# A change to a kernel

A Trainium2 kernel in raw Bass. Each change is traced through the code before it is run; then its result is given, and at the end why.

## The inputs

The reference program's inputs, by name, type and shape:

~~~text
L0_attn_x: float32 [4, 1024, 256]
L0_attn_wq: float32 [256, 256]
L0_attn_wk: float32 [256, 256]
L0_attn_wv: float32 [256, 256]
L0_attn_wo: float32 [256, 256]
L0_ffn_router_w: float32 [256, 8]
L0_ffn_router_b: float32 [8]
L0_ffn_w1: float32 [8, 256, 1024]
L0_ffn_b1: float32 [8, 1024]
L0_ffn_w2: float32 [8, 1024, 256]
L0_ffn_b2: float32 [8, 256]
L0_c: float32 [4, 256]
L0_wmod: float32 [256, 1536]
~~~

## The kernel

This version passes the check below. Parts that the changes do not touch are left out, as marked.

~~~python
from contextlib import ExitStack
import concourse.bass as bass
from concourse import mybir
ALU = mybir.AluOpType
ACT = mybir.ActivationFunctionType
AX = mybir.AxisListType
F32 = mybir.dt.float32
BF16 = mybir.dt.bfloat16
I32 = mybir.dt.int32
U32 = mybir.dt.uint32
P = 128
B, T, D = 4, 1024, 256
N = B * T
NT = T // P
NTALL = N // P
KD = D // P
NH, HD = 16, 16
HG = 4
NG = NH // HG
TOPK = 64
E, DFF, CAP = 8, 1024, 512
FO = DFF // P
CC = CAP // P
ROW = D + E
BIG = 1.0e30
TAKEN = -3.0e38
EPS = 1e-5
def build_kernel(nc, x, wq, wk, wv, wo, router_w, router_b, w1, b1, w2, b2, c, wmod, out):
    with ExitStack() as ctx:
        def sb(name, shape, dt=F32):
            return ctx.enter_context(nc.sbuf_tensor(name, shape, dt))
        def sem(name):
            return ctx.enter_context(nc.semaphore(name))
        out_rows = out.rearrange("b t d -> (b t) d")
        h_table = nc.dram_tensor("h_table", [N, ROW], F32, kind="Internal").ap()
        gb_table = nc.dram_tensor("gb_table", [B, D], F32, kind="Internal").ap()
        ps = ctx.enter_context(nc.psum_tensor("ps", [P, 8, 512], F32))
# ... lines 38 to 58 left out
        def sba(name, shape, dt=F32):
            return att.enter_context(nc.sbuf_tensor(name, shape, dt))
# ... lines 61 to 76 left out
        def sf(name, shape, dt=F32):
            return fst.enter_context(nc.sbuf_tensor(name, shape, dt))
        PB = 4
# ... lines 80 to 99 left out
        o_t = sf("o_t", [P, KD, T])
        qk = sf("qk", [P, NT, 2 * NH, HD])
        vv = sf("vv", [P, 2, NT, NH, HD + 1])
        k_st = sf("k_st", [P, 2, NT, HG, 2, HD])
        q_st = sf("q_st", [P, 2, NT, HG, 2, HD])
        o_tok = sf("o_tok", [P, NT, NH, HD])
        mx = sf("mx", [P, T], BF16)
        qm = sf("qm", [P, 2, T], BF16)
        over = sf("over", [P, P], BF16)
        k_not = sf("k_not", [P, T], BF16)
        minus1 = sf("minus1", [P, 1], BF16)
        left = sf("left", [P, T], BF16)
        kd = sf("kd", [P, 2, T])
        ks = sf("ks", [P, 2, P])
        qx = sf("qx", [P, 2, T])
# ... lines 115 to 131 left out
        carry = sf("carry", [P, 1])
# ... lines 133 to 151 left out
        back = sf("back", [P, P], BF16)
        part_r = sf("part_r", [P, P])
        partner = sf("partner", [P, P], BF16)
        kinds = sf("kinds", [P, P], BF16)
        TINY = 1e-30
        FAR = 2.0 ** 60
        f_const, f_ones = sem("f_const"), sem("f_ones")
        f_x, f_xr, f_xfree = (sem(n) for n in ("f_x", "f_xr", "f_xfree"))
        f_var, f_rstd, f_xhat, f_hT, f_yev, f_one, f_keep, f_cnt = (sem(n) for n in (
            "f_var", "f_rstd", "f_xhat", "f_hT", "f_yev", "f_one", "f_keep", "f_cnt"))
        f_full = [sem(f"f_full{i}") for i in range(3)]
        f_free = [sem(f"f_free{i}") for i in range(3)]
        f_mfull, f_mfree, f_stage = sem("f_mfull"), sem("f_mfree"), sem("f_stage")
        f_kp, f_cnr, f_uq, f_wk, f_pv, f_O, f_osb = (sem(n) for n in (
            "f_kp", "f_cnr", "f_uq", "f_wk", "f_pv", "f_O", "f_osb"))
# ... lines 167 to 174 left out
        UNITS = (((1, 128, 384), (3, 384, 128)), ((0, 0, 512),), ((2, 256, 256), (6, 768, 256)), ((4, 512, 512),),
                 ((0, 512, 512),), ((1, 512, 512),), ((2, 512, 512),), ((3, 512, 512),), ((5, 640, 384), (7, 896, 128)))
        NU = len(UNITS)
        GA = B * NG
        FIRST = (1, 4)
        ring_at, m_at, pv_at = {}, {}, {}
        def buf(u):
            q = ring_at[u] % 3
            return ps[:, 2 * q:2 * q + 2, :]
        def full_of(u):
            return f_full[ring_at[u] % 3], ring_at[u] // 3 + 1
        def free_of(u):
            return f_free[ring_at[u] % 3], ring_at[u] // 3 + 1
        def heads(g):
            return slice(HG * g, HG * g + HG)
        def p_of(gi, u):
            return p_buf[:, (NU * gi + u) % PB]
        def y_of(b, t):
            if b == 0 and t % 2:
                return y_abs2, y_val2, y_one2[:, :, :]
            return y_abs1[:, :, :], y_val1[:, :, :], y_one1[:, :, :]
        def h_of(b, half):
            return h_t2 if b == 0 and half else h_t[:, :, :]
        LAST = B - 1
        def norm_group(b):
            return 1 if b == LAST - 1 else 3
        def halves(b):
            return ((0,), (1,)) if b == LAST else ((0, 1),)
        def tiles_of(hs):
            return range(4 * hs[0], 4 * hs[-1] + 4)
        def y_turn(b, t):
            i = NT * b + t
            return i if b else i - 1
        def staged(kind, n):
            if n == 0:
                return 1 + (kind[0] == "Q") + 2 * int(kind[1])
            return 2 * n + 3 + (kind[0] == "Q")
        with nc.Block() as blk:
            @blk.tensor
            def _(pe):
                def begin(u):
                    i = ring_at[u] = len(ring_at)
                    if i >= 3:
                        pe.wait_ge(f_free[i % 3], i // 3)
                def m_begin(k):
                    i = m_at[k] = len(m_at)
                    if i:
                        pe.wait_ge(f_mfree, i)
                def m_drained(k):
                    pe.wait_ge(f_mfree, m_at[k] + 1)
                def turn_c():
                    m_begin(("C",))
                    pe.wait_ge(s_const, 1)
                    pe.wait_ge(f_csig, 1)
                    for k in range(KD):
                        m = pe.transpose(ps[:, 7, k * B:(k + 1) * B], c_sig[:, k * P:(k + 1) * P], ident[0:B, 0:B])
                    m.then_inc(f_mfull, 1)
                def mod_cols(o, lo, hi):
                    for m6 in range(lo * KD, hi * KD):
                        for k in range(KD):
                            m = pe.matmul(o[:, (m6 - lo * KD) * B:(m6 - lo * KD + 1) * B], wmod_sb[:, k, m6 * P:(m6 + 1) * P],
                                          c_t[:, k, :], start=k == 0, stop=k == KD - 1)
                    return m
                def first_mod():
                    m_begin(("M01",))
                    pe.wait_ge(s_mload, 16)
                    pe.wait_ge(f_ct, 1)
                    mod_cols(ps[:, 7, :], 0, 2).then_inc(f_mfull, 1)
                def other_mod():
                    u = ("MT",)
                    begin(u)
                    pe.wait_ge(s_mload2, 16)
                    mod_cols(buf(u)[:, 0, :], 2, 6).then_inc(full_of(u)[0], 1)
                def mod_as_rows():
                    u = ("MR",)
                    begin(u)
                    for bank, lo, n in ((0, 3 * D, 2 * D), (1, 5 * D, D)):
                        for k in range(KD):
                            m = pe.matmul(buf(u)[0:B, bank, 0:n], c_t[:, k, :], wmod_sb[:, k, lo:lo + n],
                                          start=k == 0, stop=k == KD - 1)
                    m.then_inc(full_of(u)[0], 1)
# ... lines 256 to 295 left out
                def zero_rank(n):
                    m_begin(("G", n))
                    pe.wait_ge(f_cnr, n + 1)
                    o = ps[:, 7, 0:P]
                    pe.matmul(o, partner[:, :], left[:, 0:P], start=True, stop=False)
                    pe.matmul(o, kinds[:, :], k_not[:, 0:P], start=False, stop=False)
                    pe.matmul(o, identb[:, :], back[:, :], start=False, stop=True).then_inc(f_mfull, 1)
                def own_key(n):
                    m_begin(("D", n))
                    pe.wait_ge(f_kp, n + 1 if n == 0 else n + 2)
                    for h in range(HG):
                        m = pe.matmul(ps[:, 7, h * P:(h + 1) * P], k_one[:, h, :], kb[:, :], start=True, stop=True)
                    m.then_inc(f_mfull, 1)
                def lost(n):
                    m_begin(("W", n))
                    pe.wait_ge(f_uq, n + 1 if n == 0 else n + 2)
                    for h in range(HG):
                        o = ps[:, 7, h * P:(h + 1) * P]
                        pe.matmul(o, lw[:, h, :], upto[:, :], start=True, stop=False)
                        m = pe.matmul(o, k_opp[:, h, :], q_has[:, :], start=False, stop=True)
                    m.then_inc(f_mfull, 1)
                def scores(gi, u):
                    par = gi % 2
                    if u == 0:
                        pe.wait_ge(f_kp, gi + 1 if gi == 0 else gi + 2)
                        pe.wait_ge(f_uq, gi + 1 if gi == 0 else gi + 2)
                    if gi == 0 and u == 2:
                        mod_as_rows()
                        pe.wait_ge(f_kp, 2)
                        pe.wait_ge(f_uq, 2)
                    for a in range(2):
                        begin(("S", gi, u, a))
                    lo = 0
                    for i, t0, w in UNITS[u]:
                        diag = t0 == P * i
                        last = (i, t0, w) == UNITS[u][-1]
                        for h in range(HG):
                            r = slice(32 * h, 32 * h + 32)
                            o = buf(("S", gi, u, h // 2))[:, h % 2, lo:lo + w]
                            key = ks[r, par, :] if i == 0 else kd[r, par, P * i:P * i + P]
                            pe.matmul(o, key, qx[r, par, t0:t0 + w], start=True, stop=False)
                        for h in range(HG):
                            r = slice(32 * h, 32 * h + 32)
                            o = buf(("S", gi, u, h // 2))[:, h % 2, lo:lo + w]
                            m = pe.matmul(o, over[r, :], qm[r, par, t0:t0 + w], start=False, stop=not diag)
                            if h % 2 and last and not diag:
                                m.then_inc(full_of(("S", gi, u, h // 2))[0], 1)
                        for h in range(HG * diag):
                            o = buf(("S", gi, u, h // 2))[:, h % 2, lo:lo + P]
                            m = pe.matmul(o, identb[:, :], late[:, :], start=False, stop=True)
                            if h % 2 and last:
                                m.then_inc(full_of(("S", gi, u, h // 2))[0], 1)
                        lo += w
                def chosen(gi, c, a):
# ... lines 350 to 357 left out
                    if c == 0:
                        for h in (2 * a, 2 * a + 1):
                            m = pe.matmul(buf(u)[:, h % 2, 0:P], take[:, :], neg_in[:, h, :], start=False, stop=True)
                    m.then_inc(full_of(u)[0], 1)
                def values(gi, u, i, c, lo, t0, w, first=False):
                    o = t0 - 512 * c
                    for h in range(HG):
                        m = pe.matmul(ps[32 * h:32 * h + HD + 1, 6, o:o + w], vv[:, (gi // NG) % 2, i, HG * (gi % NG) + h, :],
                                      p_of(gi, u)[:, h, lo:lo + w], start=first, stop=False, skip_group_check=True)
                    return m
                def pv(gi, u):
                    c = 0 if u < 3 else 1
                    for a in range(2):
                        if u in FIRST:
                            pe.wait_ge(*free_of(("Z", gi, c, a)))
                        else:
                            pe.wait_ge(*free_of(("S", gi, u, a)))
                    if gi == 0 and u == 0:
                        pe.wait_ge(f_n0, 1)
                    if u in (0, 3) and 2 * gi + c:
                        pe.wait_ge(f_osb, 2 * gi + c)
                    if u == 0:
                        values(gi, 0, 1, 0, 0, 128, 384, first=True)
                        m = values(gi, 0, 3, 0, 384, 384, 128)
                    elif u == 1:
                        values(gi, 1, 0, 0, 0, 0, 128)
                        m = values(gi, 1, 0, 0, 128, 128, 384)
                    elif u == 2:
                        m = values(gi, 2, 2, 0, 0, 256, 256)
                    elif u == 8:
                        values(gi, 8, 5, 1, 0, 640, 384)
                        m = values(gi, 8, 7, 1, 384, 896, 128)
                    else:
                        m = values(gi, u, UNITS[u][0][0], 1, 0, 512, 512, first=u == 3)
                    if u == 2:
                        pe.drain().then_inc(f_O, 1)
                        return
                    m.then_inc(f_pv, 1)
                    pv_at[gi, u] = len(pv_at) + 1
                    if u == 8:
                        pe.drain().then_inc(f_O, 1)
                def pv_late(gi):
                    values(gi, 2, 6, 1, 256, 768, 256).then_inc(f_pv, 1)
                    pv_at[gi, 2] = len(pv_at) + 1
                def turn_back(gi, c):
                    m_begin(("O", gi, c))
                    pe.wait_ge(f_osb, 2 * gi + c + 1)
                    for q in range(4):
                        m = pe.transpose(ps[:, 7, q * P:(q + 1) * P], o_sb[:, q * P:(q + 1) * P], ident[:, :])
                    m.then_inc(f_mfull, 1)
                def weights_o(b):
                    m_begin(("WO", b))
                    pe.wait_ge(f_woga, b + 1)
                    for k in range(KD):
                        for h in range(KD):
                            m = pe.transpose(ps[:, 7, k * D + h * P:k * D + (h + 1) * P], wo_ga[:, h, k * P:(k + 1) * P], ident[:, :])
                    m.then_inc(f_mfull, 1)
                def spread_mod(b):
                    m_begin(("BC", b))
                    pe.matmul(ps[:, 7, :], pick_b[:, :], mod_rows[:, 0:2 * D], start=True, stop=True).then_inc(f_mfull, 1)
                def turn_o(b, half):
                    u = ("OT", b, half)
                    begin(u)
                    pe.wait_ge(f_otok, 2 * b + half + 1)
                    for t in range(4 * half, 4 * half + 4):
                        for k in range(KD):
                            m = pe.transpose(buf(u)[:, k, (t % 4) * P:(t % 4 + 1) * P],
                                             o_tok[:, t].rearrange("p h d -> p (h d)")[:, k * P:(k + 1) * P], ident[:, :])
                    m.then_inc(full_of(u)[0], 1)
                def project_o(b, half):
                    u = ("P", b, half)
# ... lines 429 to 453 left out
                def flags():
                    m_begin(("F",))
                    pe.wait_ge(f_good, 1)
                    pe.matmul(ps[0:1, 7, 0:5], ones_f[:, 0:1], good[:, :], start=True, stop=True).then_inc(f_mfull, 1)
# ... lines 458 to 572 left out
                def load_x(b, half):
                    if b or half:
                        sp.wait_ge(f_xfree, 2 * b + half)
                    sp.dma_start(x_in[:, :, :], x_v[b, :, 4 * half:4 * half + 4]).then_inc(f_x, 16)
                def load_res(b):
                    if b:
                        sp.wait_ge(f_hout, 16 * b)
                    sp.dma_start(xr[:, :, 0:D], x_v[b]).then_inc(f_xr, 16)
                def store(b):
                    sp.wait_ge(f_x2, b + 1)
                    sp.dma_start(out_v[b], xr[:, :, 0:D]).then_inc(f_out, 16)
                def store_h(b):
                    sp.wait_ge(f_pr, b + 1)
                    sp.dma_start(h_v[b], xr[:, :, :]).then_inc(f_hout, 16)
# ... lines 587 to 624 left out
            def _(pool):
                def first_rstd(b, half):
                    ts = slice(4 * half, 4 * half + 4)
                    pool.wait_ge(f_var, 2 * b + half + 1)
                    pool.tensor_tensor(rstd[:, ts], var_e[:, ts], half_neg[:, ts], ALU.pow)
                    pool.drain().then_inc(f_rstd, 1)
                def second_rstd(b, hs):
                    ts = slice(4 * hs[0], 4 * hs[-1] + 4)
                    pool.wait_ge(f_var2, b + 1 + (b == LAST) * hs[-1])
                    pool.tensor_tensor(rstd2[:, ts], var_e2[:, ts], half_neg[:, ts], ALU.pow)
                    pool.drain().then_inc(f_rstd2, 1)
                def keep(b, t):
                    pool.wait_ge(f_one, NT * b + t + 1)
                    pool.wait_ge(*free_of(("Y", b, t)))
                    if b and t == 0:
                        pool.wait_ge(f_stage, 2 * NG * b + 2)
                    y_abs, y_val, y_one = y_of(b, t)
                    pool.tensor_tensor(qk[:, t], y_val[:, 0:2 * NH], y_one[:, 0:2 * NH], ALU.mult)
                    pool.tensor_tensor(vv[:, b % 2, t, :, 0:HD], y_val[:, 2 * NH:3 * NH], y_one[:, 2 * NH:3 * NH], ALU.mult)
                    pool.drain().then_inc(f_keep, 1)
# ... lines 645 to 656 left out
                          allow_small_or_imprecise_dtypes=True)
                pool.iota(p_col[:, :], [[0, 1]], base=0, channel_multiplier=1,
                          allow_small_or_imprecise_dtypes=True)
                pool.iota(tile_no[:, :], [[P, NTALL]], base=0, channel_multiplier=0,
                          allow_small_or_imprecise_dtypes=True)
                pool.memset(late[:, :], 0.0)
                pool.memset(over[:, :], -(1.0 + 2.0 ** -7))
                pool.memset(upto[:, :], 1.0)
                pool.memset(tie[:, :], 0.0)
                pool.memset(part_r[:, :], 0.0)
                pool.memset(y_hi[:, :], 0.0)
                pool.memset(y_lo[:, :], 1.0)
                pool.memset(y_most[:, :], 0.0)
# ... lines 670 to 682 left out
                for h in range(HG):
# ... lines 684 to 686 left out
                    pool.affine_select(part_r[:, lo:lo + HD], part_r[:, lo:lo + HD], [[-1, HD]],
                                       ALU.not_equal, 1.0, base=-lo - HD, channel_multiplier=1)
                pool.drain().then_inc(f_const, 1)
                first_rstd(0, 1)
                for t in range(NT):
                    keep(0, t)
                for k in range(15):
                    for m in range(3):
                        pool.memset(bit_u[:, k, m:m + 1], (m + 1) << (28 - 2 * k))
                    pool.memset(bit_f[:, k:k + 1], float(1 << (28 - 2 * k)))
                pool.wait_ge(s_const, 2)
                pool.affine_select(before_e[:, :], same_e[:, :], [[1, P]], ALU.is_gt, 0.0, base=0,
                                   channel_multiplier=-1)
                for b in range(B):
                    if b + 1 < B:
                        first_rstd(b + 1, 0)
                    if b:
                        second_rstd(b - 1, (0, 1))
                    if b + 1 < B:
                        for t in range(2):
                            keep(b + 1, t)
                        first_rstd(b + 1, 1)
                        for t in range(2, NT):
                            keep(b + 1, t)
                for hs in halves(LAST):
                    second_rstd(LAST, hs)
            @blk.scalar
            def _(act):
                def take_w(i):
                    act.wait_ge(*full_of(("WT", i)))
                    for w in ((0, 1), (2,))[i]:
                        act.activation(w_t[:, :, w * D:(w + 1) * D],
                                       buf(("WT", i))[:, w % 2, :].rearrange("p (k d) -> p k d", k=KD), ACT.Copy).then_inc(f_wt, 1)
                    act.drain().then_inc(free_of(("WT", i))[0], 1)
                def take_mod_cols():
                    act.wait_ge(*full_of(("MT",)))
                    act.activation(mod_t[:, 2:6, :, :], buf(("MT",))[:, 0, 0:4 * KD * B].rearrange(
                        "p (j k b) -> p j k b", j=4, k=KD), ACT.Copy).then_inc(free_of(("MT",))[0], 1)
                def take_mod_rows():
                    act.wait_ge(*full_of(("MR",)))
                    act.activation(mod_rows[:, 0:2 * D], buf(("MR",))[0:B, 0, :], ACT.Copy)
                    act.activation(g_row, buf(("MR",))[0:B, 1, 0:D], ACT.Copy).then_inc(free_of(("MR",))[0], 1)
                    act.drain().then_inc(f_mraw, 1)
                def stage_half(half):
                    act.wait_ge(f_keep, 4 * half + 4)
                    ts = slice(4 * half, 4 * half + 4)
                    for dst, lo in ((k_st, NH), (q_st, 0)):
                        for s in range(2):
                            m = act.activation(dst[:, 0, ts, :, s, :], qk[:, ts, lo:lo + HG, :], ACT.Copy)
                        m.then_inc(f_stage, 1)
# ... lines 737 to 747 left out
                def count_kept(b, t):
                    i = NT * b + t
                    act.wait_ge(f_one, i + 1)
                    y_abs, y_val, y_one = y_of(b, t)
                    act.activation(y_abs.rearrange("p h d -> p (h d)"), y_one.rearrange("p j d -> p (j d)"),
                                   ACT.Copy, accum_out=y_cnt[:, t:t + 1])
                    act.drain().then_inc(f_cnt, 1)
                def stage(n):
                    b, g = divmod(n, NG)
                    act.wait_ge(f_keep, NT * (b + 1))
                    for dst, lo in ((k_st, NH), (q_st, 0)):
                        for s in range(2):
                            m = act.activation(dst[:, n % 2, :, :, s, :], qk[:, :, lo + HG * g:lo + HG * g + HG, :], ACT.Copy)
                        m.then_inc(f_stage, 1)
                def rows(kind, n):
                    act.wait_ge(f_mfull, m_at[kind, n] + 1)
                    lo = 512 * int(kind[1])
                    if kind == "K0":
                        act.activation(ks[:, n % 2, :], ps[:, 7, 0:P], ACT.Identity, scale=sgn[:, :])
                    out_r = kd[:, n % 2, lo:lo + 512] if kind[0] == "K" else qx[:, n % 2, lo:lo + 512]
                    act.activation(out_r, ps[:, 7, :], ACT.Relu, scale=sgn[:, :]).then_inc(f_mfree, 1)
# ... lines 769 to 776 left out
                def out_bank(gi, c):
                    i = 2 * gi + c
                    act.wait_ge(f_O, i + 1)
                    if i:
                        act.wait_ge(f_mfull, m_at["O", (i - 1) // 2, (i - 1) % 2] + 1)
                    act.activation(o_sb[:, :], ps[:, 6, :], ACT.Copy).then_inc(f_osb, 1)
                def evict_t(kind, b, half):
                    u = (kind, b, half)
                    act.wait_ge(*full_of(u))
                    act.activation(o_t[:, :, 512 * half:512 * half + 512], buf(u), ACT.Copy).then_inc(free_of(u)[0], 1)
                def router_exp(b, hs):
                    ts = slice(4 * hs[0], 4 * hs[-1] + 4)
                    act.wait_ge(f_lm, b + 1 + (b == LAST) * hs[-1])
                    act.activation(logit[:, ts, :], logit[:, ts, :], ACT.Exp).then_inc(f_lexp, 1)
# ... lines 791 to 878 left out
            def _(dve):
                def m_full(k):
                    dve.wait_ge(f_mfull, m_at[k] + 1)
                def constants():
                    dve.memset(ps[:, 6, :], 0.0).then_inc(f_n0, 1)
                    dve.memset(onesz[:, :, :], 0.0)
                    dve.memset(minus1[:, :], -1.0)
                    dve.drain()
                    for h in range(HG):
                        dve.memset(onesz[32 * h:32 * h + 32, h, :], 1.0)
                    dve.wait_ge(f_const, 1)
                    dve.tensor_reduce(sgn[:, :], ident[:, :].rearrange("p (h s d) -> p s h d", s=2, d=HD)[:, 0], AX.XY, ALU.add)
                    dve.tensor_tensor(partner[:, :], part_r[:, :], ident[:, :], ALU.add)
                    dve.tensor_scalar(kinds[:, :], part_r[:, :], -16384.0, None, ALU.mult)
                    dve.tensor_scalar(take[:, :], ident[:, :], 8192.0, None, ALU.mult)
                    dve.drain()
                    dve.scalar_tensor_tensor(kinds[:, :], ident[:, :], 512.0, kinds[:, :], ALU.mult, ALU.add)
                    dve.tensor_scalar(sgn[:, :], sgn[:, :], 2.0, -1.0, ALU.mult, ALU.add)
                    dve.drain().then_inc(f_ones, 1)
                def router_constants():
                    dve.tensor_reduce(e_of_q[:, :], ident[:, :].rearrange("p (a e) -> p e a", e=E), AX.X, ALU.add)
                    dve.drain()
                    dve.tensor_copy(same_e[:, :].rearrange("p (a e) -> p a e", e=E),
                                    e_of_q[:, :].unsqueeze(1).to_broadcast([P, P // E, E]))
                    dve.drain().then_inc(s_const, 1)
                def silu():
                    dve.wait_ge(f_cexp, 1)
                    dve.tensor_scalar(c_sig, c_sig, 1.0, None, ALU.add)
                    dve.drain()
                    dve.reciprocal(c_sig, c_sig)
                    dve.drain()
                    dve.tensor_tensor(c_sig, c_sig, c_sb, ALU.mult).then_inc(f_csig, 1)
                def take_c():
                    m_full(("C",))
                    dve.tensor_copy(c_t[:, :, :], ps[:, 7, 0:KD * B].rearrange("p (k b) -> p k b", k=KD)).then_inc(f_mfree, 1)
                    dve.drain().then_inc(f_ct, 1)
                def take_first_mod():
                    m_full(("M01",))
                    n = KD * B
                    dve.tensor_copy(mod_t[:, 0, :, :].rearrange("p k b -> p (k b)"), ps[:, 7, 0:n])
                    dve.tensor_scalar(mod_t[:, 1, :, :].rearrange("p k b -> p (k b)"), ps[:, 7, n:2 * n], 1.0, None,
                                      ALU.add).then_inc(f_mfree, 1)
                    dve.drain()
# ... lines 922 to 936 left out
                def first_half_keys():
                    dve.wait_ge(f_mfree, m_at["K0", 0] + 1)
                    h = slice(0, 512)
                    dve.tensor_scalar(k_not[:, h], kd[:, 0, h], 0.0, None, ALU.is_le)
                    dve.drain()
                    dve.tensor_tensor_scan(left[:, h], k_not[:, h], minus1[:, :].to_broadcast([P, 512]), TOPK + 0.5,
                                           ALU.add, ALU.add)
                    dve.drain().then_inc(f_cnr, 1)
                    dve.tensor_tensor_scan(mx[:, h], kd[:, 0, h], kd[:, 0, h], 0.0, ALU.max, ALU.max)
                    dve.scalar_tensor_tensor(kb[:, :], k_not[:, 0:P], FAR, kd[:, 0, 0:P], ALU.mult, ALU.add)
                    dve.scalar_tensor_tensor(k_one[:, :, :], kd[:, 0, 0:P].unsqueeze(1).to_broadcast([P, HG, P]), 0.0,
                                             onesz[:, :, :], ALU.is_gt, ALU.mult)
                    dve.scalar_tensor_tensor(k_opp[:, :, :], ks[:, 0, :].unsqueeze(1).to_broadcast([P, HG, P]), 0.0,
                                             onesz[:, :, :], ALU.is_lt, ALU.mult)
                    dve.drain()
                    dve.scalar_tensor_tensor(kd[:, 0, h], k_not[:, h], -FAR, kd[:, 0, h], ALU.mult, ALU.add).then_inc(f_kp, 1)
                def first_half_queries():
                    dve.wait_ge(f_mfree, m_at["Q0", 0] + 1)
                    h = slice(0, 512)
                    dve.tensor_tensor(qm[:, 0, h], qx[:, 0, h], mx[:, h], ALU.mult)
                    dve.scalar_tensor_tensor(uq[:, h], qx[:, 0, h], 0.0, left[:, h], ALU.is_gt, ALU.mult)
                    dve.tensor_scalar(q_has[:, :], qx[:, 0, 0:P], 0.0, 1024.0, ALU.is_gt, ALU.mult)
                    dve.drain().then_inc(f_uq, 1)
                def second_half_keys():
                    dve.wait_ge(f_mfree, m_at["K1", 0] + 1)
                    h = slice(512, T)
                    dve.tensor_scalar(k_not[:, h], kd[:, 0, h], 0.0, None, ALU.is_le)
                    dve.tensor_copy(carry[:, :], left[:, 511:512])
                    dve.drain()
                    dve.tensor_tensor_scan(left[:, h], k_not[:, h], minus1[:, :].to_broadcast([P, 512]), carry[:, :],
                                           ALU.add, ALU.add)
                    dve.drain()
                    dve.tensor_copy(carry[:, :], mx[:, 511:512])
                    dve.drain()
                    dve.tensor_tensor_scan(mx[:, h], kd[:, 0, h], kd[:, 0, h], carry[:, :], ALU.max, ALU.max)
                    dve.tensor_tensor(n_lo[:, :], n_lo[:, :], left[:, T - 1:T], ALU.min)
                    dve.drain()
                    dve.scalar_tensor_tensor(kd[:, 0, h], k_not[:, h], -FAR, kd[:, 0, h], ALU.mult, ALU.add).then_inc(f_kp, 1)
                def second_half_queries():
                    dve.wait_ge(f_mfree, m_at["Q1", 0] + 1)
                    h = slice(512, T)
                    dve.tensor_tensor(qm[:, 0, h], qx[:, 0, h], mx[:, h], ALU.mult)
                    dve.scalar_tensor_tensor(uq[:, h], qx[:, 0, h], 0.0, left[:, h], ALU.is_gt, ALU.mult)
                    dve.drain().then_inc(f_uq, 1)
                def norm_stats(b, half):
                    if b:
                        dve.wait_ge(f_x, 16 * (2 * (b - 1) + half + 1))
                    else:
                        dve.wait_ge(f_x0[half], 16)
                    ts = slice(4 * half, 4 * half + 4)
                    for t in range(4):
                        dve.bn_stats(st[:, t, :], x_in[:, t, :] if b else xr[:, 4 * half + t, 0:D])
                    dve.drain()
                    for t in range(4):
                        dve.bn_aggr(mv[:, 4 * half + t, :], st[:, t, :])
                    dve.drain()
                    dve.tensor_scalar(var_e[:, ts], mv[:, ts, 1], EPS, None, ALU.add).then_inc(f_var, 1)
                def normalize(b, half):
                    dve.wait_ge(f_rstd, 2 * b + half + 1)
                    for t in range(4 * half, 4 * half + 4):
                        dve.tensor_scalar(x_in[:, t % 4, :], x_in[:, t % 4, :] if b else xr[:, t, 0:D], mv[:, t, 0:1], rstd[:, t:t + 1],
                                          ALU.subtract, ALU.mult).then_inc(f_xhat, 1)
                def modulate(b, half):
                    u = ("T", b, half)
                    dve.wait_ge(*full_of(u))
                    v = ("Y", b - 1, NT - 1 if b > 1 else 3) if half == 0 else ("Y", b, 3)
                    if b:
                        dve.wait_ge(*full_of(v))
                    for k in range(KD):
                        m = dve.tensor_scalar(h_of(b, half)[:, k, :], buf(u)[:, k, :], mod_t[:, 1, k, b:b + 1], mod_t[:, 0, k, b:b + 1],
                                              ALU.mult, ALU.add)
                    dve.drain().then_inc(free_of(u)[0], 1)
                    dve.nop().then_inc(f_hT, 1)
                    dve.nop().then_inc(f_xfree, 1)
                def one_feature(b, t):
                    i = NT * b + t
                    dve.wait_ge(f_yev, i + 1)
                    y_abs, y_val, y_one = y_of(b, t)
                    dve.tensor_reduce(y_mx[:, b % 2, t, :], y_abs, AX.X, ALU.max)
                    dve.drain()
                    if y_turn(b, t) > 0:
                        dve.wait_ge(f_keep, y_turn(b, t))
                        dve.wait_ge(f_cnt, y_turn(b, t))
                    dve.tensor_tensor(y_one, y_abs,
                                      y_mx[:, b % 2, t, :].unsqueeze(2).to_broadcast([P, 3 * NH, HD]),
                                      ALU.is_equal).then_inc(f_one, 1)
# ... lines 1023 to 1032 left out
                def key_counts(n):
                    kx = kd[:, n % 2, :]
                    dve.wait_ge(f_mfree, m_at["K1", n] + 1)
                    dve.tensor_scalar(k_not[:, :], kx, 0.0, None, ALU.is_le)
                    dve.drain()
                    dve.tensor_tensor_scan(left[:, :], k_not[:, :], minus1[:, :].to_broadcast([P, T]), TOPK + 0.5,
                                           ALU.add, ALU.add)
                    dve.drain().then_inc(f_cnr, 1)
                def keys(n):
                    par = n % 2
                    kx = kd[:, par, :]
                    dve.tensor_tensor_scan(mx[:, :], kx, kx, 0.0, ALU.max, ALU.max)
                    dve.tensor_tensor(n_lo[:, :], n_lo[:, :], left[:, T - 1:T], ALU.min)
                    dve.scalar_tensor_tensor(kb[:, :], k_not[:, 0:P], FAR, kx[:, 0:P], ALU.mult, ALU.add)
                    dve.scalar_tensor_tensor(k_one[:, :, :], kx[:, 0:P].unsqueeze(1).to_broadcast([P, HG, P]), 0.0,
                                             onesz[:, :, :], ALU.is_gt, ALU.mult)
                    dve.scalar_tensor_tensor(k_opp[:, :, :], ks[:, par, :].unsqueeze(1).to_broadcast([P, HG, P]), 0.0,
                                             onesz[:, :, :], ALU.is_lt, ALU.mult)
                    dve.drain()
                    dve.scalar_tensor_tensor(kx, k_not[:, :], -FAR, kx, ALU.mult, ALU.add).then_inc(f_kp, 1)
                def queries(n):
                    par = n % 2
                    dve.wait_ge(f_mfree, m_at["Q1", n] + 1)
                    dve.tensor_tensor(qm[:, par, :], qx[:, par, :], mx[:, :], ALU.mult)
                    dve.scalar_tensor_tensor(uq[:, :], qx[:, par, :], 0.0, left[:, :], ALU.is_gt, ALU.mult)
                    dve.tensor_scalar(q_has[:, :], qx[:, par, 0:P], 0.0, 1024.0, ALU.is_gt, ALU.mult)
                    dve.drain().then_inc(f_uq, 1)
                def zero_rank(n):
                    m_full(("G", n))
                    dve.tensor_scalar(z_rank[:, :], ps[:, 7, 0:P], 15872.0, 2.0 ** -6, ALU.add, ALU.max).then_inc(f_mfree, 1)
                    dve.drain()
                    with nc.allow_low_precision("compared with half-integers of seven bits"):
                        dve.reciprocal(wk_r[:, :], z_rank[:, :]).then_inc(f_wk, 1)
                def losers(n):
                    b, g = divmod(n, NG)
                    m_full(("D", n))
                    for h in range(HG):
                        j = NH + HG * g + h
                        m = dve.scalar_tensor_tensor(lw[:, h, :], ps[:, 7, h * P:(h + 1) * P], y_mx[:, b % 2, 0, j:j + 1],
                                                     tie[:, :], ALU.subtract, ALU.is_lt)
                    m.then_inc(f_mfree, 1)
                def negatives(n):
                    m_full(("W", n))
                    dve.tensor_tensor(neg_in[:, :, :], ps[:, 7, :].rearrange("p (h t) -> p h t", h=HG),
                                      thr_w[:, :].unsqueeze(1).to_broadcast([P, HG, P]), ALU.is_ge).then_inc(f_mfree, 1)
                def mask(gi, c, a):
                    u = ("Z", gi, c, a)
                    dve.wait_ge(*free_of(("S", gi, FIRST[c], a)))
                    dve.wait_ge(*full_of(u))
                    pb = p_of(gi, FIRST[c])[:, 2 * a:2 * a + 2, :]
                    dve.scalar_tensor_tensor(pb, buf(u), 1.0, pb, ALU.is_gt, ALU.mult).then_inc(free_of(u)[0], 1)
# ... lines 1084 to 1100 left out
                def take_weights(b):
                    m_full(("WO", b))
                    dve.tensor_copy(wo_t[:, :, :], ps[:, 7, :].rearrange("p (k d) -> p k d", k=KD)).then_inc(f_mfree, 1)
                def take_mod(b):
                    m_full(("BC", b))
                    dve.tensor_copy(bc[:, :], ps[:, 7, :]).then_inc(f_mfree, 1)
# ... lines 1107 to 1125 left out
                def last_center(half):
                    dve.drain()
                    for t in range(4):
                        dve.scalar_tensor_tensor(x_in[:, t, :], xr[:, 4 * half + t, 0:D], mv2[:, 4 * half + t, 0:1], bc[:, D:2 * D],
                                                 ALU.subtract, ALU.mult)
# ... lines 1131 to 1183 left out
                def flag():
                    m_full(("F",))
                    dve.tensor_reduce(good[0:1, 0:1], ps[0:1, 7, 0:5], AX.X, ALU.add).then_inc(f_mfree, 1)
                    dve.drain()
                    dve.tensor_scalar(bad_f[:, :], good[0:1, 0:1], 5.0 * P, None, ALU.is_lt)
# ... lines 1189 to 1194 left out
                norm_stats(0, 1)
                normalize(0, 1)
                one_feature(0, 0)
                modulate(0, 1)
                one_feature(0, 1)
                constants()
                for t in range(2, 7):
                    one_feature(0, t)
                first_half_keys()
                one_feature(0, 7)
                first_half_queries()
                zero_rank(0)
                losers(0)
                negatives(0)
                second_half_keys()
                second_half_queries()
                for gi in range(GA):
                    b, g = divmod(gi, NG)
                    n = gi + 1
                    more, pre, post = n < GA, b + 1 < B, b > 0
                    tiles = pre and g in (1, 2)
                    t0 = 4 * (g - 1)
                    if g == 0 and post:
# ... lines 1218 to 1298 left out
        def sg(name, shape, dt=F32):
            return gen.enter_context(nc.sbuf_tensor("gen_" + name, shape, dt))
# ... lines 1301 to 1445 left out
                        def turn(t):
                            pe.wait_ge(s_xhat, NT * b + t + 1)
                            for k in range(KD):
                                m = pe.transpose(ps[:, t % 2, k * P:(k + 1) * P], x_in[:, t, k * P:(k + 1) * P], ident[:, :])
                            m.then_inc(s_xT, 1)
# ... lines 1451 to 1667 left out
        WB = 4
# ... lines 1669 to 1716 left out
                def load_weights(e):
                    sp.dma_start(w1_sb[:, e % WB], w1[e].rearrange("(k p) f -> p k f", p=P)).then_inc(s_w12[e % WB], 16)
                    sp.dma_start(w2_sb[:, e % WB], w2[e].rearrange("(k p) f -> p k f", p=P)).then_inc(s_w12[e % WB], 16)
# ... lines 1720 to 1768 left out
                def turn(e):
                    pe.wait_ge(s_g[e], 16 * CC)
                    for k in range(KD):
                        for q in range(CC):
                            m = pe.transpose(ps[:, k, q * P:(q + 1) * P], tok[:, e, q, k * P:(k + 1) * P], ident[:, :])
                    m.then_inc(s_tT, 1)
# ... lines 1775 to 1851 left out
                def take_ids(e):
                    dve.wait_ge(s_ids, e + 1)
                    for q in range(CC):
                        dve.tensor_copy(ids[32 * q:32 * q + 32, e, :],
                                        ps[0:32, 7, e * 16:(e + 1) * 16].rearrange("p (c q) -> p c q", q=4)[:, :, q])
                    dve.drain().then_inc(s_idx, 1)
# ... lines 1858 to 1873 left out
                def take_turned(e):
                    dve.wait_ge(s_tT, e + 1)
                    dve.tensor_copy(tok_t[:, e % 2], ps[:, 0:2, :])
                    dve.drain().then_inc(s_tt, 1)
# ... lines 1878 to 1967 left out
_INS = ["L0_attn_x", "L0_attn_wq", "L0_attn_wk", "L0_attn_wv", "L0_attn_wo", "L0_ffn_router_w", "L0_ffn_router_b",
        "L0_ffn_w1", "L0_ffn_b1", "L0_ffn_w2", "L0_ffn_b2", "L0_c", "L0_wmod"]
_OUTS = [((B, T, D), "float32")]
def kernel(**inputs):
# ... lines 1972 to 1977 left out
    for name in _INS:
        a = _np.ascontiguousarray(inputs[name])
        arrays[f"in_{name}_dram"] = a
        args.append(nc.dram_tensor(f"in_{name}_dram", a.shape, _mybir.dt.from_np(a.dtype), kind="ExternalInput").ap())
    for i, (shape, dtype) in enumerate(_OUTS):
        dt = _mybir.dt.from_np(_np.dtype(dtype))
        args.append(nc.dram_tensor(f"out_{i}_dram", shape, dt, kind="ExternalOutput").ap())
# ... lines 1985 to 1988 left out
~~~

## The check

Each version is built for the chip and then run in the instruction-level simulator with its race detector on. The run must end, and the outputs must be finite and agree with the reference within bounds. A version can fail by a data race, a semaphore race, a deadlock, NaN or inf, wrong values, a read of memory that it has not written, or a refusal by the build. The simulator fills memory that was never written with NaN and refuses most reads of bytes that still belong to an earlier tile.

## Change 1, to the kernel above

~~~diff
--- before.py
+++ after.py
@@ -103,8 +103,11 @@
         k_st = sf("k_st", [P, 2, NT, HG, 2, HD])
         q_st = sf("q_st", [P, 2, NT, HG, 2, HD])
         o_tok = sf("o_tok", [P, NT, NH, HD])
-        mx = sf("mx", [P, T], BF16)
-        qm = sf("qm", [P, 2, T], BF16)
+        mx = sf("mx", [P, 512])
+        qm = sf("qm", [P, 2, 512], BF16)
+        k_far = sf("k_far", [P, T], BF16)
+        k_max = sf("k_max", [P, 1])
+        k_max1 = sf("k_max1", [P, 1])
         over = sf("over", [P, P], BF16)
         k_not = sf("k_not", [P, T], BF16)
         minus1 = sf("minus1", [P, 1], BF16)
@@ -155,7 +158,7 @@
         kinds = sf("kinds", [P, P], BF16)
         TINY = 1e-30
         FAR = 2.0 ** 60
-        f_const, f_ones = sem("f_const"), sem("f_ones")
+        f_const, f_ones, f_tri = sem("f_const"), sem("f_ones"), sem("f_tri")
         f_x, f_xr, f_xfree = (sem(n) for n in ("f_x", "f_xr", "f_xfree"))
         f_var, f_rstd, f_xhat, f_hT, f_yev, f_one, f_keep, f_cnt = (sem(n) for n in (
             "f_var", "f_rstd", "f_xhat", "f_hT", "f_yev", "f_one", "f_keep", "f_cnt"))
@@ -178,6 +181,9 @@
         GA = B * NG
         FIRST = (1, 4)
         ring_at, m_at, pv_at = {}, {}, {}
+        DIAG = (2, 3, 8)
+        def tri_of(gi, u):
+            return len(DIAG) * gi + DIAG.index(u) + 1
         def buf(u):
             q = ring_at[u] % 3
             return ps[:, 2 * q:2 * q + 2, :]
@@ -317,24 +323,25 @@
                 def scores(gi, u):
                     par = gi % 2
                     if u == 0:
-                        pe.wait_ge(f_kp, gi + 1 if gi == 0 else gi + 2)
-                        pe.wait_ge(f_uq, gi + 1 if gi == 0 else gi + 2)
+                        pe.wait_ge(f_kp, gi + 2)
+                        pe.wait_ge(f_uq, gi + 2)
                     if gi == 0 and u == 2:
                         mod_as_rows()
-                        pe.wait_ge(f_kp, 2)
-                        pe.wait_ge(f_uq, 2)
                     for a in range(2):
                         begin(("S", gi, u, a))
                     lo = 0
                     for i, t0, w in UNITS[u]:
-                        diag = t0 == P * i
+                        early = t0 < 512
+                        diag = early and t0 == P * i
                         last = (i, t0, w) == UNITS[u][-1]
                         for h in range(HG):
                             r = slice(32 * h, 32 * h + 32)
                             o = buf(("S", gi, u, h // 2))[:, h % 2, lo:lo + w]
                             key = ks[r, par, :] if i == 0 else kd[r, par, P * i:P * i + P]
-                            pe.matmul(o, key, qx[r, par, t0:t0 + w], start=True, stop=False)
-                        for h in range(HG):
+                            m = pe.matmul(o, key, qx[r, par, t0:t0 + w], start=True, stop=not early)
+                            if h % 2 and last and not early:
+                                m.then_inc(full_of(("S", gi, u, h // 2))[0], 1)
+                        for h in range(HG * early):
                             r = slice(32 * h, 32 * h + 32)
                             o = buf(("S", gi, u, h // 2))[:, h % 2, lo:lo + w]
                             m = pe.matmul(o, over[r, :], qm[r, par, t0:t0 + w], start=False, stop=not diag)
@@ -367,10 +374,12 @@
                     return m
                 def pv(gi, u):
                     c = 0 if u < 3 else 1
+                    if u in (3, 8):
+                        pe.wait_ge(f_tri, tri_of(gi, u))
                     for a in range(2):
                         if u in FIRST:
                             pe.wait_ge(*free_of(("Z", gi, c, a)))
-                        else:
+                        elif u not in (3, 8):
                             pe.wait_ge(*free_of(("S", gi, u, a)))
                     if gi == 0 and u == 0:
                         pe.wait_ge(f_n0, 1)
@@ -397,6 +406,7 @@
                     if u == 8:
                         pe.drain().then_inc(f_O, 1)
                 def pv_late(gi):
+                    pe.wait_ge(f_tri, tri_of(gi, 2))
                     values(gi, 2, 6, 1, 256, 768, 256).then_inc(f_pv, 1)
                     pv_at[gi, 2] = len(pv_at) + 1
                 def turn_back(gi, c):
@@ -633,6 +643,16 @@
                     pool.wait_ge(f_var2, b + 1 + (b == LAST) * hs[-1])
                     pool.tensor_tensor(rstd2[:, ts], var_e2[:, ts], half_neg[:, ts], ALU.pow)
                     pool.drain().then_inc(f_rstd2, 1)
+                def tri(gi, u):
+                    for a in range(2):
+                        pool.wait_ge(*free_of(("S", gi, u, a)))
+                    lo = 0
+                    for i, t0, w in UNITS[u]:
+                        if t0 == P * i and t0 >= 512:
+                            p = p_of(gi, u)[:, :, lo:lo + P]
+                            m = pool.affine_select(p, p, [[0, HG], [1, P]], ALU.is_ge, 0.0, base=0, channel_multiplier=-1)
+                        lo += w
+                    m.then_inc(f_tri, 1)
                 def keep(b, t):
                     pool.wait_ge(f_one, NT * b + t + 1)
                     pool.wait_ge(*free_of(("Y", b, t)))
@@ -660,7 +680,7 @@
                 pool.iota(tile_no[:, :], [[P, NTALL]], base=0, channel_multiplier=0,
                           allow_small_or_imprecise_dtypes=True)
                 pool.memset(late[:, :], 0.0)
-                pool.memset(over[:, :], -(1.0 + 2.0 ** -7))
+                pool.memset(over[:, :], -(1.0 - 2.0 ** -7))
                 pool.memset(upto[:, :], 1.0)
                 pool.memset(tie[:, :], 0.0)
                 pool.memset(part_r[:, :], 0.0)
@@ -697,17 +717,27 @@
                 pool.wait_ge(s_const, 2)
                 pool.affine_select(before_e[:, :], same_e[:, :], [[1, P]], ALU.is_gt, 0.0, base=0,
                                    channel_multiplier=-1)
-                for b in range(B):
-                    if b + 1 < B:
+                for gi in range(GA):
+                    b, g = divmod(gi, NG)
+                    pre, post = b + 1 < B, b > 0
+                    tiles = pre and g in (1, 2)
+                    t0 = 4 * (g - 1)
+                    if g == 1 and post:
+                        second_rstd(b - 1, (0, 1))
+                    if g == 0 and pre:
                         first_rstd(b + 1, 0)
-                    if b:
-                        second_rstd(b - 1, (0, 1))
-                    if b + 1 < B:
-                        for t in range(2):
-                            keep(b + 1, t)
+                    if tiles:
+                        keep(b + 1, t0)
+                    tri(gi, 2)
+                    tri(gi, 3)
+                    if tiles:
+                        keep(b + 1, t0 + 1)
+                    if g == 1 and pre:
                         first_rstd(b + 1, 1)
-                        for t in range(2, NT):
-                            keep(b + 1, t)
+                    if tiles:
+                        keep(b + 1, t0 + 2)
+                        keep(b + 1, t0 + 3)
+                    tri(gi, 8)
                 for hs in halves(LAST):
                     second_rstd(LAST, hs)
             @blk.scalar
@@ -942,18 +972,17 @@
                     dve.tensor_tensor_scan(left[:, h], k_not[:, h], minus1[:, :].to_broadcast([P, 512]), TOPK + 0.5,
                                            ALU.add, ALU.add)
                     dve.drain().then_inc(f_cnr, 1)
-                    dve.tensor_tensor_scan(mx[:, h], kd[:, 0, h], kd[:, 0, h], 0.0, ALU.max, ALU.max)
+                    dve.tensor_tensor_scan(mx[:, :], kd[:, 0, h], kd[:, 0, h], 0.0, ALU.max, ALU.max)
+                    dve.tensor_scalar(k_far[:, h], k_not[:, h], -FAR, None, ALU.mult)
                     dve.scalar_tensor_tensor(kb[:, :], k_not[:, 0:P], FAR, kd[:, 0, 0:P], ALU.mult, ALU.add)
                     dve.scalar_tensor_tensor(k_one[:, :, :], kd[:, 0, 0:P].unsqueeze(1).to_broadcast([P, HG, P]), 0.0,
                                              onesz[:, :, :], ALU.is_gt, ALU.mult)
                     dve.scalar_tensor_tensor(k_opp[:, :, :], ks[:, 0, :].unsqueeze(1).to_broadcast([P, HG, P]), 0.0,
                                              onesz[:, :, :], ALU.is_lt, ALU.mult)
-                    dve.drain()
-                    dve.scalar_tensor_tensor(kd[:, 0, h], k_not[:, h], -FAR, kd[:, 0, h], ALU.mult, ALU.add).then_inc(f_kp, 1)
+                    dve.drain().then_inc(f_kp, 1)
                 def first_half_queries():
                     dve.wait_ge(f_mfree, m_at["Q0", 0] + 1)
                     h = slice(0, 512)
-                    dve.tensor_tensor(qm[:, 0, h], qx[:, 0, h], mx[:, h], ALU.mult)
                     dve.scalar_tensor_tensor(uq[:, h], qx[:, 0, h], 0.0, left[:, h], ALU.is_gt, ALU.mult)
                     dve.tensor_scalar(q_has[:, :], qx[:, 0, 0:P], 0.0, 1024.0, ALU.is_gt, ALU.mult)
                     dve.drain().then_inc(f_uq, 1)
@@ -966,16 +995,18 @@
                     dve.tensor_tensor_scan(left[:, h], k_not[:, h], minus1[:, :].to_broadcast([P, 512]), carry[:, :],
                                            ALU.add, ALU.add)
                     dve.drain()
-                    dve.tensor_copy(carry[:, :], mx[:, 511:512])
-                    dve.drain()
-                    dve.tensor_tensor_scan(mx[:, h], kd[:, 0, h], kd[:, 0, h], carry[:, :], ALU.max, ALU.max)
+                    dve.tensor_reduce(k_max1[:, :], kd[:, 0, h], AX.X, ALU.max)
+                    dve.tensor_scalar(k_far[:, h], k_not[:, h], -FAR, None, ALU.mult)
                     dve.tensor_tensor(n_lo[:, :], n_lo[:, :], left[:, T - 1:T], ALU.min)
                     dve.drain()
-                    dve.scalar_tensor_tensor(kd[:, 0, h], k_not[:, h], -FAR, kd[:, 0, h], ALU.mult, ALU.add).then_inc(f_kp, 1)
+                    dve.tensor_tensor(k_max[:, :], mx[:, 511:512], k_max1[:, :], ALU.max)
+                    dve.drain()
+                    dve.tensor_scalar(ks[:, 0, :], ks[:, 0, :], k_max[:, :], None, ALU.subtract)
+                    dve.scalar_tensor_tensor(kd[:, 0, :], kd[:, 0, :], k_max[:, :], k_far[:, :], ALU.subtract, ALU.add).then_inc(f_kp, 1)
+                    dve.scalar_tensor_tensor(qm[:, 0, :], mx[:, :], k_max[:, :], qx[:, 0, 0:512], ALU.subtract, ALU.mult)
                 def second_half_queries():
                     dve.wait_ge(f_mfree, m_at["Q1", 0] + 1)
                     h = slice(512, T)
-                    dve.tensor_tensor(qm[:, 0, h], qx[:, 0, h], mx[:, h], ALU.mult)
                     dve.scalar_tensor_tensor(uq[:, h], qx[:, 0, h], 0.0, left[:, h], ALU.is_gt, ALU.mult)
                     dve.drain().then_inc(f_uq, 1)
                 def norm_stats(b, half):
@@ -1041,19 +1072,23 @@
                 def keys(n):
                     par = n % 2
                     kx = kd[:, par, :]
-                    dve.tensor_tensor_scan(mx[:, :], kx, kx, 0.0, ALU.max, ALU.max)
+                    dve.tensor_tensor_scan(mx[:, :], kx[:, 0:512], kx[:, 0:512], 0.0, ALU.max, ALU.max)
+                    dve.tensor_reduce(k_max1[:, :], kx[:, 512:T], AX.X, ALU.max)
+                    dve.tensor_scalar(k_far[:, :], k_not[:, :], -FAR, None, ALU.mult)
                     dve.tensor_tensor(n_lo[:, :], n_lo[:, :], left[:, T - 1:T], ALU.min)
                     dve.scalar_tensor_tensor(kb[:, :], k_not[:, 0:P], FAR, kx[:, 0:P], ALU.mult, ALU.add)
                     dve.scalar_tensor_tensor(k_one[:, :, :], kx[:, 0:P].unsqueeze(1).to_broadcast([P, HG, P]), 0.0,
                                              onesz[:, :, :], ALU.is_gt, ALU.mult)
                     dve.scalar_tensor_tensor(k_opp[:, :, :], ks[:, par, :].unsqueeze(1).to_broadcast([P, HG, P]), 0.0,
                                              onesz[:, :, :], ALU.is_lt, ALU.mult)
-                    dve.drain()
-                    dve.scalar_tensor_tensor(kx, k_not[:, :], -FAR, kx, ALU.mult, ALU.add).then_inc(f_kp, 1)
+                    dve.tensor_tensor(k_max[:, :], mx[:, 511:512], k_max1[:, :], ALU.max)
+                    dve.drain()
+                    dve.tensor_scalar(ks[:, par, :], ks[:, par, :], k_max[:, :], None, ALU.subtract)
+                    dve.scalar_tensor_tensor(kx, kx, k_max[:, :], k_far[:, :], ALU.subtract, ALU.add).then_inc(f_kp, 1)
                 def queries(n):
                     par = n % 2
                     dve.wait_ge(f_mfree, m_at["Q1", n] + 1)
-                    dve.tensor_tensor(qm[:, par, :], qx[:, par, :], mx[:, :], ALU.mult)
+                    dve.scalar_tensor_tensor(qm[:, par, :], mx[:, :], k_max[:, :], qx[:, par, 0:512], ALU.subtract, ALU.mult)
                     dve.scalar_tensor_tensor(uq[:, :], qx[:, par, :], 0.0, left[:, :], ALU.is_gt, ALU.mult)
                     dve.tensor_scalar(q_has[:, :], qx[:, par, 0:P], 0.0, 1024.0, ALU.is_gt, ALU.mult)
                     dve.drain().then_inc(f_uq, 1)
@@ -1198,16 +1233,15 @@
                 modulate(0, 1)
                 one_feature(0, 1)
                 constants()
-                for t in range(2, 7):
+                for t in range(2, NT):
                     one_feature(0, t)
                 first_half_keys()
-                one_feature(0, 7)
                 first_half_queries()
                 zero_rank(0)
                 losers(0)
-                negatives(0)
                 second_half_keys()
                 second_half_queries()
+                negatives(0)
                 for gi in range(GA):
                     b, g = divmod(gi, NG)
                     n = gi + 1
~~~

### Trace

1. Hunks in order.
- Allocations: `mx` becomes [P,512] F32 and `qm` [P,2,512] BF16. New are `k_far` [P,T] BF16, `k_max` and `k_max1` [P,1].
- New semaphore `f_tri`, with `DIAG` and `tri_of`.
- `scores`: u==0 waits for gi+2 on `f_kp` and `f_uq`. The `over` and `late` matmuls run only for t0<512.
- `pv` u 3 and 8, and `pv_late`, wait on `f_tri`.
- Pool: new `tri`, `over` gets another constant, and the main loop now goes by gi.
- DVE: `first_half_keys`, `first_half_queries`, `second_half_keys`, `second_half_queries`, `keys` and `queries` subtract `k_max`.
- DVE start: `one_feature(0, 7)` moves earlier and `negatives(0)` later.

2. Space. `mx` was 2048 bytes per partition and stays 2048. `qm` falls from 4096 to 2048. `k_far` adds 2048, and two scalars add 8 bytes plus padding. Growth is almost nil, so no sum is needed.

3. Does every score bank still signal once per half?
- u=1 is `(0,0,512)`: early and diagonal, so the signal comes from the `late` loop at h=1 and h=3.
- u=2: `(2,256,256)` is early but not last, so it gives no signal. `(6,768,256)` is late and last, so the key matmul signals with stop=True.
- u=4 signals on the key matmul. u=8 signals on `(7,896,128)` only.
- Each head has its own bank through `h // 2` and `h % 2`, so row tiles do not meet in one bank. The counts agree.

4. Is the arithmetic sound? For t<512 the sum is q(k−K) − (1−2^-7)(m−K)q = q(k−m) + 2^-7(m−K)q. With m≤K this stays at or below zero. For t≥512 it is q(k−K), also at or below zero. Future keys are included in K, so they do not overflow before they are masked. 127/128 is exact in bf16. Absent keys get −2^60 through `k_far`, also exact. No overflow appears.

5. Does `tri` clear the right triangle? u=2 selects `(6,768,256)` at lo=256. u=3 selects `(4,512,512)` at lo=0. u=8 selects lo=0 and lo=384. The pattern `[[0, HG], [1, P]]` with channel multiplier −1 keeps t−p≥0, where p is the key. The operand is `p_buf` in SBUF, which Pool can reach. Each unit has at least one select, so `m` is bound.

6. Is `p_buf` ordered? `tri` waits on `free_of(("S", gi, u, a))` for both halves. The last select increments `f_tri`, and PE waits for 3gi+1, 3gi+2 or 3gi+3. For u=8 the second select carries the increment. The Trainium skill's GPSIMD page says that each core takes instructions in turn and that completion joins all eight, so the first select is finished too. `pv(gi, 2)` reads columns 0..255 while Pool writes 256..383, so these are disjoint. Slot reuse goes through PE: `f_pv` follows the `f_tri` wait. The body of `exps` is left out, so its own wait is not visible.

7. Can Pool's new order block? For b=0, g=1 it runs keep(1,0), tri(1,2), tri(1,3), keep(1,1), `first_rstd(1,1)`, keep(1,2), keep(1,3), tri(1,8). keep(1,0) needs `f_stage` ≥ 2·4·1+2 = 10. That is 4 from group 0 plus 2 each from groups 1 to 3, so stage(3) must come before ACT depends on tri(1,3). The ACT call order is left out, so this cannot be closed or turned into a cycle.

8. Does moving `negatives(0)` deadlock? It drains bank 7 for ("W",0), and `second_half_keys` waits for K1 to be drained. If PE placed W before K1, PE would wait for W's drain while DVE waits for K1. If K1 and Q1 precede W, both orders work, because ACT drains K1 and Q1. Likewise scores(0,0) now needs `f_kp` 2, so K1 must be turned before it. PE's call order is left out. The risk stays open and no cycle is shown.

9. The first group on DVE. `second_half_keys` writes `k_max1` with `tensor_reduce`, then `k_far` and `n_lo`, then runs `dve.drain()`. It then writes `k_max` from `mx` and `k_max1`, drains again, and reads `k_max` in three instructions. The increment of `f_kp` sits on the `kd` instruction after the `ks` write, in a FIFO engine. `qm` is written after that increment, but the drain in `second_half_queries` precedes `f_uq` reaching 2, and scores waits for it. This group closes.

10. Group n=1, `keys(1)`. Ahead of it `key_counts(1)` drains, so `k_not` and `left` are settled. Then the instructions are:
- `tensor_tensor_scan(mx[:, :], ...)` writes `mx`, column 511 last.
- `tensor_reduce(k_max1[:, :], ...)` writes `k_max1`.
- `k_far`, `n_lo`, `kb`, `k_one` and `k_opp` follow.
- `tensor_tensor(k_max[:, :], mx[:, 511:512], k_max1[:, :], ALU.max)` reads both.
- Only then comes `dve.drain()`.

Is there a drain or a wait between the two writes and this read? There is none. The removed drain used to stand after `k_opp`, and the new one stands after the `k_max` write.

11. Does queue order close it? The Trainium skill's VectorE page says the pipeline flush is no data-visibility fence and that a same-engine read after write needs a semaphore. It also reports that one intervening op removed the stale read on silicon, and here five stand between. So the chip's values may well be right. A race detector, however, asks for an ordering edge, and distance is not one. The sibling in step 9 has two ops between `k_max1` and its reader and still drains; every printed DVE read after write in the version before the change also has a drain. Here `mx` and `k_max1` are read with no edge, at n=1 and in every later group.

12. Other new accesses in `keys`. `ks` and `kx` are rewritten after the drain, and `k_far` is read after it. `queries(n)` reads `k_max`, written before that drain, and `mx`, also before it. `mx` of the next group is overwritten after the drain in `queries`. These close.

13. Weighing. The unordered pair on `mx[:, 511:512]` and `k_max1` in `keys` is in the printed lines on every schedule. The possible deadlocks of steps 7 and 8 rest on unseen call order; one at the start would be met before group 1. The forecast is a data race reported on the DVE in `keys(1)`.

Verdict before the run: it fails with a data race (chance of passing: 12 in 100).

### Result

The version failed with a data race.

~~~text
RaceCondition: Single-core race (core 0)
READ(mx) without proper synchronization with prior op WRITE(mx) which is DVE instruction #130, but this READ is only synchronized with DVE instructions through #123.
Prior Instruction I-6877 : DVE TensorScalarPtr out=[dt.float32@mx_set:[[512, 128], [1, 512]]] in=[dt.float32@kd_set+1024:[[2048, 128], [1, 512]], 0, dt.float32@kd_set+1024:[[2048, 128], [1, 512]]] op0=AluOpType.max reverse0=False op1=AluOpType.max reverse1=False apply_transpose=False is_tensor_scalar_addr=False is_scalar_tensor_tensor=True is_tensor_tensor_scan=True negate_second_output=False 
Current Instruction I-6884 : DVE TensorTensor out=[dt.float32@k_max_set:[[1, 128], [1, 1]]] in=[dt.float32@mx_set+511:[[512, 128], [1, 1]], dt.float32@k_max1_set:[[1, 128], [1, 1]]] op=AluOpType.max 
~~~

## Trying a fix

Steps 10 and 11 found it: in `keys(1)` the `k_max` instruction I-6884 reads `mx` element 511, written by scan I-6877, DVE #130, while synchronization reaches only #123. `k_max1` is equally unordered. A drain before this read covers both; the printed sibling `second_half_keys` already has one.

~~~diff
--- before.py
+++ after.py
@@ -1082,4 +1082,5 @@
                     dve.scalar_tensor_tensor(k_opp[:, :, :], ks[:, par, :].unsqueeze(1).to_broadcast([P, HG, P]), 0.0,
                                              onesz[:, :, :], ALU.is_lt, ALU.mult)
+                    dve.drain()
                     dve.tensor_tensor(k_max[:, :], mx[:, 511:512], k_max1[:, :], ALU.max)
                     dve.drain()
~~~

The new drain follows both the scan and the reduce, so the `k_max` read is ordered after them; the existing drain still orders `k_max` before its readers. No semaphore count or allocation changes. The remaining risk is the interleaving on Pool: `keep(1, 0)` needs `f_stage` at 10 before `tri(1, 2)`, and the ACT order is left out. A later race or deadlock could have been hidden, but a pass is likely. Chance of passing: 84 in 100.

The patched version passed the check.

The run confirms the missing order in `keys` and that nothing hidden behind it fails the check; the patched version was not run on a chip. The drain cures the fault and keeps every part of the change. "`keys(1)`" rests on the left-out main loop: the message fixes only that n is odd.

## Why change 1 failed

The race detector decides it, for it asks for an ordering edge; the Trainium skill's VectorE page says that the automatic pipeline flush is no data-visibility fence. Before the change, the `mx` that `keys` writes was first read in `queries`, behind the drain after `k_opp`. The page reports that one intervening DVE op removed the stale reads it measured on trn2; six stand between the `mx` pair, so a chip would likely read right values (not run).

The trace in hindsight. The forecast was right. Step 10 decided it, by listing `keys` in order and finding no drain before the `k_max` line. Step 11's "five stand between" is right for `k_max1`; for the reported `mx` pair it is six.

Step 1 is false where it says that all six named DVE functions subtract `k_max`: only `second_half_keys`, `keys` and `queries` do. `first_half_keys` only changes its `mx` scan, writes `k_far`, drops the `kd` rewrite and moves the `f_kp` increment from it to the drain, and the two half-query functions only lose their `qm` line.

Step 4 is false in "Absent keys get −2^60 through `k_far`": that holds for `kd`, but key tile 0 comes from `ks`, which only has `k_max` subtracted. Its bound for t<512 also needs k≤m, which a future key in a diagonal tile may break; such keys are left to the `late` matmul.

Steps 6, 7 and 8 rested on left-out lines: the body of `exps` and the ACT and PE call orders. Step 10's place for `key_counts(1)` rested on the unprinted main loop. The patched version keeps all of that and adds one drain, so the deadlock doubts of 7 and 8 did not occur in the simulator.

To carry over. When a DVE instruction is added or a drain is moved, list every operand that the affected instructions read and find the drain or semaphore wait between its last DVE writer and the read. Intervening instructions may spare the chip, but they give the race detector no edge.
